# A change to a kernel

A Trainium2 kernel in raw Bass. Each change is traced through the code before it is run; then its result is given, and at the end why.

## The kernel

This version passes the check below. Parts that the changes do not touch are left out, as marked.

~~~python
from contextlib import ExitStack
import concourse.bass as bass
from concourse import mybir
ALU = mybir.AluOpType
ACT = mybir.ActivationFunctionType
F32 = mybir.dt.float32
BF16 = mybir.dt.bfloat16
AX_X = mybir.AxisListType.X
P = 128
NB, C, IMG = 16, 64, 32
S = IMG * IMG
HALF = S // 2
PAIRS = NB // 2
EPS = 1e-5
DMA = 16
# ... lines 16 to 24 left out
def layer_norm_phase(nc, sem, x_d, gain, shift, mean_m, out_d):
    with ExitStack() as ctx:
        sb = lambda name, shape, dt=F32: ctx.enter_context(nc.sbuf_tensor(name, shape, dt))
# ... lines 28 to 31 left out
        xn = sb("ln_xn", [P, FLIGHT, S])
# ... lines 33 to 36 left out
        consts_in, eps_set, mean_done, xc_done, sq_done, var_done, ln_done, rstd_done, xhat_done, xn_done, xn_free = (
            sem(f"ln_{n}") for n in ("consts_in", "eps_set", "mean_done", "xc_done", "sq_done", "var_done",
                                     "ln_done", "rstd_done", "xhat_done", "xn_done", "xn_free"))
        x_in = [sem(f"ln_x_in{n}") for n in range(FLIGHT // 2)]
        stored = [sem(f"ln_stored{n}") for n in range(FLIGHT // 2)]
# ... lines 42 to 46 left out
        def _(sp):
            def load(i, u):
                sp.wait_ge(xc_done, FLIGHT * i + u + 1)
                sp.dma_start(x[:, u, :], xv[bass.ds(FLIGHT * i + u, 1)].rearrange("a p s -> (a p) s")).then_inc(x_in[u // 2], DMA)
# ... lines 51 to 117 left out
def attention_phase(nc, sem, xn_d, wqkvT, ident_bf, attn_d):
# ... lines 119 to 136 left out
        found, at = [], 0
# ... lines 138 to 157 left out
        same = [u for u in UNITS[stage] if (u[1] == "max") == is_max]
# ... lines 159 to 162 left out
        at = UNITS[stage].index(unit)
# ... lines 164 to 170 left out
    with ExitStack() as ctx:
        sb = lambda name, shape, dt=F32: ctx.enter_context(nc.sbuf_tensor(name, shape, dt))
        ps = lambda name, shape: ctx.enter_context(nc.psum_tensor(name, shape, F32))
        xn = sb("at_xn", [P, S])
        w = sb("at_w", [P, 3 * INNER])
        ident = sb("at_ident", [P, P], BF16)
# ... lines 177 to 181 left out
        KH = sb("at_KH", [P, 2, S], BF16)
# ... lines 183 to 200 left out
        def hs(h):
            return slice(h * HALF, (h + 1) * HALF)
# ... lines 203 to 219 left out
        def _(sp):
# ... lines 221 to 223 left out
            def load_x(b):
                for rows in (slice(0, C), slice(C, P)):
                    sp.dma_start(xn[rows, :], xn_d[bass.ds(b, 1)].rearrange("a c s -> (a c) s")).then_inc(xn_in, DMA)
# ... lines 227 to 381 left out
        def _(act):
# ... lines 383 to 389 left out
            def period(grp, par, stage):
                for s in range(STEPS):
                    half, kb = divmod(s, KB)
                    if stage != "lead":
# ... lines 394 to 397 left out
                        for pair in range(2):
                            act.wait_ge(sc_ready, 2 * (STEPS * grp + s) + pair + 1)
                            two = slice(2 * pair, 2 * pair + 2)
# ... lines 401 to 494 left out
def feed_forward_conv_phase(nc, sem, attn_d, x_d, wpT, b_proj, g2, beta2, w1T, b1, w2T, b2, mean_m,
# ... lines 496 to 498 left out
    M = FF // P
    PADDED = IMG + 2
    KH = 3
    with ExitStack() as ctx:
        sb = lambda name, shape, dt=F32: ctx.enter_context(nc.sbuf_tensor(name, shape, dt))
# ... lines 504 to 507 left out
        cw = sb("fc_cw", [P, 2, 2 * KH, C])
        cols = sb("fc_cols", [P, 12])
# ... lines 510 to 524 left out
        res = sb("fc_res", [P, 2, S])
# ... lines 526 to 531 left out
            sem(f"fc_{n}") for n in ("cleared", "eps_set", "first_in", "consts_in", "vectors_in", "bn_ln", "bn_inv", "bn_tmp", "bn_done", "proj_done", "y_done",
                                     "mean_done", "yc_done", "sq_done", "var_done", "ln_done", "rstd_done", "xhat_done",
                                     "yn_done", "ff1_done", "relu_done", "ff2_done", "y2_done", "pad1_first", "pad1_second",
                                     "conv1_done", "c1_done", "pad2_second",
                                     "conv2_done", "res_done", "out_done", "out_free", "total_done"))
        in_sem = [sem(f"fc_in{u}") for u in range(2)]
        stored = [sem(f"fc_stored{u}") for u in range(2)]
# ... lines 539 to 544 left out
        def hs(h):
            return slice(h * HALF, (h + 1) * HALF)
# ... lines 547 to 563 left out
        def _(sp):
            sp.dma_start(wp[:], wpT.rearrange("(g p) c -> p g c", p=P)).then_inc(first_in, DMA)
            sp.dma_start(mm[:], mean_m).then_inc(first_in, DMA)
            def load(i, u):
                sp.wait_ge(y_done, 2 * i + u + 1)
                sp.wait_ge(proj_done, 2 * i + u + 1)
                for b in range(2):
                    for g in range(GROUPS):
                        sp.dma_start(att[:, u, b, g, :], av[bass.ds(2 * i + u, 1), b, g].rearrange("a q s -> (a q) s"))\
                            .then_inc(in_sem[u], DMA)
                sp.dma_start(x[:, u, :], xv[bass.ds(2 * i + u, 1)].rearrange("a p s -> (a p) s")).then_inc(in_sem[u], DMA)
# ... lines 575 to 587 left out
        def _(pe):
# ... lines 589 to 594 left out
            def conv(dst, src, n, u, h):
                for t in range(2 * KH):
                    y0, x0 = h * IMG // 2 + t % KH, 2 * (t // KH)
                    for b in range(2):
                        m = nc.tensor.matmul(dst[u][rows(b), hs(h)], cw[:, n, t, :],
                                             src[:, u, b, y0:y0 + IMG // 2, x0:x0 + IMG],
                                             start=(t == 0), stop=(t == 2 * KH - 1))
                return m
# ... lines 603 to 662 left out
        def _(act):
# ... lines 664 to 675 left out
            def deviations_and_hidden(i, u):
# ... lines 677 to 680 left out
                for t in range(2 * M):
                    act.wait_ge(ff1_done, (2 * i + u) * 2 * M + t + 1)
                    nc.scalar.activation(hid[:, u, t // M, t % M, :], (B, A)[t % 2][u][:], ACT.Relu,
                                         bias=b1c[:, t % M:t % M + 1]).then_inc(relu_done, 1)
# ... lines 685 to 714 left out
        def _(dve):
# ... lines 716 to 719 left out
            for n in range(2):
                nc.vector.memset(cw[C:P, n, KH:, :], 0.0).then_inc(cleared, 1)
            nc.vector.memset(total[:], 0.0).then_inc(total_done, 2)
            for n in range(2):
                dve.wait_ge(bn_inv, n + 1)
                k = 4 * n
                nc.vector.tensor_tensor(bn[:, k + 1:k + 2], bn[:, k + 1:k + 2], cols[:, k + 4:k + 5], ALU.mult).then_inc(bn_tmp, 1)
                dve.wait_ge(bn_tmp, 2 * n + 1)
                nc.vector.tensor_tensor(bn[:, k + 3:k + 4], bn[:, k + 1:k + 2], cols[:, k + 6:k + 7], ALU.mult).then_inc(bn_tmp, 1)
                dve.wait_ge(bn_tmp, 2 * n + 2)
                nc.vector.tensor_tensor(bn[:, k + 2:k + 3], cols[:, k + 5:k + 6], bn[:, k + 3:k + 4],
                                        ALU.subtract).then_inc(bn_done, 1)
            dve.wait_ge(bn_done, 2)
            def add_x(i, u):
                dve.wait_ge(proj_done, 2 * i + u + 3)
                nc.vector.scalar_tensor_tensor(out=y[:, u, :], in0=A[u][:], scalar=cols[:, 0:1], in1=x[:, u, :],
                                               op0=ALU.add, op1=ALU.add).then_inc(y_done, 1)
            def centre(i, u):
                dve.wait_ge(mean_done, 2 * i + u + 1)
                nc.vector.tensor_tensor(yc[:, u, :], y[:, u, :], B[u][:], ALU.subtract).then_inc(yc_done, 1)
            def scale(i, u):
                dve.wait_ge(rstd_done, 2 * i + u + 1)
                nc.vector.tensor_tensor(yn[:, u, :], yc[:, u, :], rstd[:, u, :], ALU.mult).then_inc(xhat_done, 1)
                dve.wait_ge(xhat_done, 2 * i + u + 1)
                nc.vector.tensor_scalar(yn[:, u, :], yn[:, u, :], cols[:, 1:2], cols[:, 2:3], ALU.mult, ALU.add)\
                    .then_inc(yn_done, 1)
            def add_y(i, u):
                dve.wait_ge(ff2_done, 2 * i + u + 1)
                nc.vector.scalar_tensor_tensor(out=y2[:, u, :], in0=B[u][:], scalar=cols[:, 3:4],
                                               in1=y[:, u, :], op0=ALU.add, op1=ALU.add).then_inc(y2_done, 1)
# ... lines 750 to 758 left out
            def a_pass(back, front):
# ... lines 760 to 769 left out
                nc.vector.scalar_tensor_tensor(out=res[:, u, :], in0=B[u][:], scalar=bn[:, 5:6],
                                               in1=y2[:, u, :], op0=ALU.mult, op1=ALU.add).then_inc(res_done, 1)
# ... lines 772 to 775 left out
                nc.vector.tensor_tensor(total[:], total[:], acc[:, u:u + 1], ALU.add).then_inc(total_done, 1)
# ... lines 777 to 780 left out
        def _(pool):
            pool.sem_inc(out_free, 2)
            for n, v in enumerate(vectors):
                pool.dma_start(cols[:, n:n + 1], for_both_images(v)).then_inc(vectors_in, DMA)
            for m in range(M):
                pool.dma_start(b1c[:, m:m + 1], b1[m * P:(m + 1) * P].rearrange("(p o) -> p o", o=1)).then_inc(vectors_in, DMA)
            for pad in (pad1, pad2):
                nc.gpsimd.memset(pad[:], 0.0).then_inc(cleared, 1)
            with pool.Fori(0, ROUNDS) as i:
                for u in range(2):
                    pool.wait_ge(out_done, 2 * i + u + 1)
                    pool.dma_start(ov[bass.ds(2 * i + u, 1)].rearrange("a p s -> (a p) s"), out[:, u, :]).then_inc(stored[u], DMA)
                    pool.wait_ge(stored[u], (i + 1) * DMA)
                    pool.sem_inc(out_free, 1)
def whitening_phase(nc, sem, x_d, total, pair_m, mask_m, ident_m, centred, wm):
    NC, ITERATIONS = 16, 5
    ROUNDS = PAIRS // 2
    with ExitStack() as ctx:
        sb = lambda name, shape, dt=F32: ctx.enter_context(nc.sbuf_tensor(name, shape, dt))
        pm = sb("wh_pair", [P, P])
        mask = sb("wh_mask", [P, P])
        ident = sb("wh_ident", [P, P])
# ... lines 803 to 812 left out
        diag = sb("wh_diag", [P, P])
# ... lines 814 to 817 left out
        consts_in, mean_sum, mean_done, xc_done, kept, turned_done, xt_done, gram_part, gram_done, pe_step, dve_step, act_step = (
            sem(f"wh_{n}") for n in ("consts_in", "mean_sum", "mean_done", "xc_done", "kept", "turned_done",
                                     "xt_done", "gram_part", "gram_done", "pe_step", "dve_step", "act_step"))
# ... lines 821 to 824 left out
        def _(sp):
            sp.dma_start(pm[:], pair_m).then_inc(consts_in, DMA)
            sp.dma_start(mask[:], mask_m).then_inc(consts_in, DMA)
            sp.dma_start(ident[:], ident_m).then_inc(consts_in, DMA)
# ... lines 829 to 833 left out
        def _(pe):
            pe.wait_ge(consts_in, 3 * DMA)
            nc.tensor.matmul(small[:, 0:1], pm[:], total[:], start=True, stop=True).then_inc(mean_sum, 1)
            pe.sem_inc(turned_done, 2)
            with pe.Fori(0, ROUNDS) as i:
                for u in range(2):
                    pe.wait_ge(xc_done, 2 * i + u + 3)
                    pe.wait_ge(xt_done, 2 * i + u + 1)
                    for k in range(S // P):
                        m = nc.tensor.transpose(turned[u][:, k * P:(k + 1) * P], xc[:, u, k * P:(k + 1) * P], ident[:])
# ... lines 844 to 863 left out
        def _(act):
            nc.scalar.preload_act_table_set("natural_log_exp_and_others")
            act.sem_inc(xt_done, 2)
            act.sem_inc(kept, 2)
            with act.Fori(0, ROUNDS) as i:
                for u in range(2):
                    act.wait_ge(xc_done, 2 * i + u + 3)
                    nc.scalar.activation(centred[:, bass.ds(2 * i + u, 1), :].rearrange("p a s -> p (a s)"), xc[:, u, :],
                                         ACT.Copy).then_inc(kept, 1)
                    act.wait_ge(turned_done, 2 * i + u + 3)
                    act.wait_ge(gram_done, 2 * i + u + 1)
                    nc.scalar.activation(xt[:, u, :], turned[u][:], ACT.Copy).then_inc(xt_done, 1)
# ... lines 876 to 880 left out
        def _(dve):
            nc.vector.memset(gram[:], 0.0).then_inc(gram_done, 2)
            dve.wait_ge(mean_sum, 1)
            nc.vector.tensor_scalar(mean[:], small[:, 0:1], 1.0 / (NB * S), None, ALU.mult).then_inc(mean_done, 1)
            dve.wait_ge(mean_done, 1)
            dve.sem_inc(xc_done, 2)
            with dve.Fori(0, ROUNDS) as i:
                for u in range(2):
# ... lines 889 to 891 left out
                    nc.vector.tensor_scalar(xc[:, u, :], x[:, u, :], mean[:, 0:1], None, ALU.subtract).then_inc(xc_done, 1)
                for u in range(2):
                    dve.wait_ge(gram_part, 2 * i + u + 1)
                    dve.wait_ge(gram_done, 2 * i + u + 2)
                    nc.vector.tensor_tensor(gram[:], gram[:], product[u][:], ALU.add).then_inc(gram_done, 1)
            dve.wait_ge(gram_done, PAIRS + 2)
            nc.vector.tensor_tensor(gram[:], gram[:], mask[:], ALU.mult).then_inc(dve_step, 1)
# ... lines 899 to 901 left out
            nc.vector.scalar_tensor_tensor(out=sigma[:], in0=small[:], scalar=1.0 / (NB * S), in1=mask[:],
                                           op0=ALU.mult, op1=ALU.mult).then_inc(dve_step, 1)
            dve.wait_ge(dve_step, 3)
            nc.vector.scalar_tensor_tensor(out=sigma[:], in0=ident[:], scalar=EPS, in1=sigma[:],
                                           op0=ALU.mult, op1=ALU.add).then_inc(dve_step, 1)
            dve.wait_ge(dve_step, 4)
            nc.vector.tensor_tensor(diag[:], sigma[:], ident[:], ALU.mult).then_inc(dve_step, 1)
            dve.wait_ge(dve_step, 5)
            nc.vector.tensor_reduce(col[:, 0:1], diag[:], AX_X, ALU.add).then_inc(dve_step, 1)
# ... lines 911 to 913 left out
            nc.vector.tensor_scalar(sn[:], sigma[:], col[:, 1:2], None, ALU.mult).then_inc(dve_step, 1)
            nc.vector.tensor_copy(pw[0][:], ident[:]).then_inc(dve_step, 1)
            for n in range(ITERATIONS):
# ... lines 917 to 920 left out
                nc.vector.tensor_scalar(half_q[:], small[:], 0.5, None, ALU.mult).then_inc(dve_step, 1)
                dve.wait_ge(dve_step, 12 + 4 * n)
                nc.vector.scalar_tensor_tensor(out=pw[0][:], in0=pw[0][:], scalar=1.5, in1=half_q[:],
                                               op0=ALU.mult, op1=ALU.subtract).then_inc(dve_step, 1)
            dve.wait_ge(dve_step, 9 + 4 * ITERATIONS)
            dve.wait_ge(act_step, 2)
            nc.vector.tensor_scalar(wm[:], pw[0][:], col[:, 3:4], None, ALU.mult).then_inc(dve_step, 1)
            dve.wait_ge(dve_step, 10 + 4 * ITERATIONS)
def whiten_norm_phase(nc, sem, x, wm, weight, bias, ln_w, ln_b, mean_m, xw_d, xn_d):
    ROUNDS = PAIRS // FLIGHT
    with ExitStack() as ctx:
        sb = lambda name, shape, dt=F32: ctx.enter_context(nc.sbuf_tensor(name, shape, dt))
        xw = sb("wn_xw", [P, FLIGHT, S])
# ... lines 934 to 936 left out
        xn = sb("wn_xn", [P, FLIGHT, S])
        mm = sb("wn_mean_m", [P, P])
        cols = sb("wn_cols", [P, 4])
# ... lines 940 to 945 left out
        stored = [sem(f"wn_stored{n}") for n in range(FLIGHT // 2)]
# ... lines 947 to 950 left out
        def _(sp):
            for n, v in enumerate((weight, bias, ln_w, ln_b)):
                sp.dma_start(cols[:, n:n + 1], for_both_images(v)).then_inc(consts_in, DMA)
            sp.dma_start(mm[:], mean_m).then_inc(consts_in, DMA)
            for dst in (xw_d, xn_d):
                sp.dma_start(dst[NB], x[0:C, 0, :]).then_inc(filled, DMA)
            sp.wait_ge(filled, 2 * DMA)
        @block.tensor
        def _(pe):
            pe.wait_ge(consts_in, 5 * DMA)
            with pe.Fori(0, ROUNDS) as i:
                for n, (src, done) in enumerate(((x, white_done), (xw, mean_done), (sq, var_done))):
                    for u in range(FLIGHT):
# ... lines 964 to 970 left out
                        for h in range(2):
                            hs = slice(h * HALF, (h + 1) * HALF)
                            m = nc.tensor.matmul(bank[u][:, hs], (wm if n == 0 else mm)[:], moving[:, hs], start=True, stop=True)
                        m.then_inc(done, 1)
        @block.scalar
        def _(act):
            nc.scalar.preload_act_table_set("natural_log_exp_and_others")
            act.wait_ge(eps_set, 1)
            act.sem_inc(ln_done, FLIGHT)
            with act.Fori(0, ROUNDS) as i:
# ... lines 981 to 983 left out
                for u in range(FLIGHT):
                    act.wait_ge(var_done, FLIGHT * i + u + 1)
                    nc.scalar.activation(rstd[:, u, :], bank[u][:], ACT.Ln, bias=eps[:]).then_inc(ln_done, 1)
# ... lines 987 to 989 left out
        def _(dve):
            nc.vector.memset(eps[:], EPS).then_inc(eps_set, 1)
            dve.wait_ge(consts_in, 5 * DMA)
            with dve.Fori(0, ROUNDS) as i:
                for u in range(FLIGHT):
                    dve.wait_ge(white_done, FLIGHT * i + u + 1)
                    dve.wait_ge(free, FLIGHT * i + u + 1)
                    nc.vector.tensor_scalar(xw[:, u, :], bank[u][:], cols[:, 0:1], cols[:, 1:2], ALU.mult, ALU.add)\
                        .then_inc(xw_done, 1)
                for u in range(FLIGHT):
                    dve.wait_ge(mean_done, FLIGHT * i + u + 1)
                    nc.vector.tensor_tensor(xc[:, u, :], xw[:, u, :], bank[u][:], ALU.subtract).then_inc(xc_done, 1)
                for u in range(FLIGHT):
                    dve.wait_ge(rstd_done, FLIGHT * i + u + 1)
                    nc.vector.tensor_tensor(xn[:, u, :], xc[:, u, :], rstd[:, u, :], ALU.mult).then_inc(xhat_done, 1)
                    dve.wait_ge(xhat_done, FLIGHT * i + u + 1)
                    nc.vector.tensor_scalar(xn[:, u, :], xn[:, u, :], cols[:, 2:3], cols[:, 3:4], ALU.mult, ALU.add)\
                        .then_inc(xn_done, 1)
        @block.gpsimd
        def _(pool):
            pool.sem_inc(free, FLIGHT)
            with pool.Fori(0, ROUNDS) as i:
                for u in range(FLIGHT):
                    pool.wait_ge(xn_done, FLIGHT * i + u + 1)
                    for dst, src in ((xw_d, xw), (xn_d, xn)):
                        pool.dma_start(view(dst)[bass.ds(FLIGHT * i + u, 1)].rearrange("a p s -> (a p) s"), src[:, u, :])\
                            .then_inc(stored[u // 2], DMA)
                    if u % 2:
                        pool.wait_ge(stored[u // 2], 4 * (i + 1) * DMA)
                        pool.sem_inc(free, 2)
def state_space_phase(nc, sem, xn_d, xw_d, w_inT, conv_w, conv_b, w_xT, w_dtT, b_dt, a_log, d_p, w_outT,
                      select_m, ident_m, rows_d, out_d):
    DI, KC = conv_w.shape
    N = a_log.shape[1]
    R = w_dtT.shape[0]
    assert DI == P and 2 * N == 32
    DEPTH = 4
    SLOTS = 8
    B_LEAD = 6
    assert N % DEPTH == 0 and N % SLOTS == 0
    with ExitStack() as ctx:
        sb = lambda name, shape, dt=F32: ctx.enter_context(nc.sbuf_tensor(name, shape, dt))
        ps = lambda name: ctx.enter_context(nc.psum_tensor(name, [P, S], F32))
        w_in = sb("ss_w_in", [P, 2 * DI])
        cw = sb("ss_cw", [P, KC])
        cols = sb("ss_cols", [P, 3])
        w_x = sb("ss_w_x", [P, 2 * N + R])
        w_dt = sb("ss_w_dt", [P, DI])
        a_neg = sb("ss_a", [P, N])
# ... lines 1039 to 1048 stand in the diff
        bc_rest = sb("ss_bc_rest", [2 * N, S])
        bc_mid = sb("ss_bc_mid", [2 * N, S], BF16)
        dt = sb("ss_dt", [P, S])
        soft = [sb(f"ss_soft{n}", [P, S]) for n in range(2)]
        lin = sb("ss_lin", [P, S])
        delta = sb("ss_delta", [P, 2, S])
        du = sb("ss_du", [P, 2, S])
        brow = sb("ss_brow", [N, 2, S])
        bsb = sb("ss_bsb", [P, SLOTS, S])
# ... lines 1058 to 1073 stand in the diff
        def hs(h):
            return slice(h * HALF, (h + 1) * HALF)
        TURN = 3
        LEAD = DEPTH - 2
        AT_X, AT_CONV, AT_Z, AT_BC, AT_REST, AT_MID, AT_DT, AT_LOW, AT_DELTA = 3, 4, 8, 9, 10, 11, 12, 12, 13
        def loop_steps(b, par):
            return [(b, par, n) for n in range(TURN, N)] + [(b + 1, 1 - par, n) for n in range(TURN)]
        def ahead(b, par, n, k):
            return (b, par, n + k) if n + k < N else (b + 1, 1 - par, n + k - N)
        @block.sync
        def _(sp):
            def load(dst, src, b, done):
# ... lines 1086 to 1093 stand in the diff
            sp.dma_start(w_x[:, 0:2 * N], w_xT[:, R:]).then_inc(consts_in, DMA)
            sp.dma_start(w_x[:, 2 * N:], w_xT[:, 0:R]).then_inc(consts_in, DMA)
            sp.dma_start(w_dt[2 * N:2 * N + R, :], w_dtT).then_inc(consts_in, DMA)
            sp.dma_start(a_neg[:], a_log).then_inc(consts_in, DMA)
            sp.dma_start(w_out[:], w_outT).then_inc(consts_in, DMA)
            sp.dma_start(select[:], select_m).then_inc(consts_in, DMA)
            sp.dma_start(ident[:], ident_m).then_inc(consts_in, DMA)
            def store(b):
                sp.wait_ge(res_done, b + 2)
                sp.dma_start(out_d[bass.ds(b, 1)].rearrange("a c s -> (a c) s"), res[:]).then_inc(stored, DMA)
            def write_rows(b, par):
                sp.wait_ge(brow_done, b + 1)
                sp.dma_start(rows_d[par], brow[:, par, :]).then_inc(rows_out, DMA)
            def spread_b(b, par, n):
                if n == 0:
                    sp.wait_ge(rows_out, (b + 2) * DMA)
                if isinstance(b, int) and b == 0:
                    if n >= SLOTS:
                        sp.wait_ge(drive_done, n - SLOTS + 1 + DEPTH)
                else:
                    sp.wait_ge(drive_done, b * N + n - SLOTS + 1 + DEPTH)
                sp.dma_start(bsb[:, n % SLOTS, :], rows_d[par, n:n + 1, :].broadcast_to([P, S])).then_inc(b_in[n % SLOTS], DMA)
            def step(b, par, n):
                if n == AT_REST:
                    write_rows(b + 1, 1 - par)
# ... lines 1119 to 1125 stand in the diff
            load(xw[:, 0, :], xw_d, 0, xw_in)
            write_rows(0, 0)
            for n in range(B_LEAD):
                spread_b(0, 0, n)
            for n in range(TURN):
                step(0, 0, n)
            with sp.Fori(0, NB // 2) as j:
                for g in range(2):
                    for now in loop_steps(2 * j + g, g):
                        step(*now)
                    between(2 * j + g, g)
            sp.wait_ge(stored, (NB + 1) * DMA)
            sp.wait_ge(xw_in, (NB + 1) * DMA)
            sp.wait_ge(rows_out, (NB + 2) * DMA)
            for b_slot in b_in:
# ... lines 1141 to 1159 stand in the diff
                    for h in range(2):
                        m = nc.tensor.matmul(aux[0:2 * N + R, hs(h)], w_x[:], u_in[:, par, hs(h)], start=True, stop=True)
                else:
                    pe.wait_ge(dt_done, b + 1)
                    pe.wait_ge(brow_done, b + 1)
                    rows = slice(2 * N, 2 * N + R)
                    for h in range(2):
                        m = nc.tensor.matmul(aux[:, hs(h)], w_dt[rows, :], dt[rows, hs(h)], start=True, stop=True)
                m.then_inc(aux_ready, 1)
            pe.sem_inc(y_ready, DEPTH)
            def spread(dst, first, b, par, n):
                for h in range(2):
                    m = nc.tensor.matmul(dst[:, hs(h)], select[:, first + n, :], bc[0:3 * 2 * N, par, hs(h)],
                                         start=True, stop=True)
                return m
# ... lines 1175 to 1183 stand in the diff
                    pe.wait_ge(low_done, b + 1)
                pe.wait_ge(seen_done, b * N + n + 1)
                spread(Cp, N, b, par, n).then_inc(c_ready, 1)
# ... lines 1187 to 1196 stand in the diff
                if n:
                    add_state(0, 0, n - 1)
            with pe.Fori(0, NB // 2) as j:
                for g in range(2):
                    b = 2 * j + g
                    before = (b, g, TURN - 1)
                    for now in loop_steps(b, g):
                        step(*now)
# ... lines 1205 to 1229 stand in the diff
                act.wait_ge(rows_out, b * DMA)
                nc.scalar.activation(brow[:, par, :], aux[0:N, :], ACT.Copy).then_inc(brow_done, 1)
            def middles(b, par):
                act.wait_ge(rest_done, b + 1)
                nc.scalar.activation(bc_mid[:], bc_rest[:], ACT.Copy).then_inc(mid_done, 1)
                nc.scalar.activation(bc[2 * N:4 * N, par, :], bc_rest[:], ACT.Copy).then_inc(mid_done, 1)
            def softplus(b):
# ... lines 1237 to 1259 stand in the diff
                for h in range(2):
                    if not (isinstance(b, int) and b == 0 and n == 0):
                        if h == 0:
                            act.wait_ge(first_half_done, b * N + n)
                        else:
                            act.wait_ge(state_done, b * N + n + DEPTH)
                    nc.scalar.activation(decay[:, hs(h)], delta[:, par, hs(h)], ACT.Exp, scale=a_neg[:, n:n + 1])\
# ... lines 1267 to 1278 stand in the diff
                    middles(b + 1, 1 - par)
                if n == AT_DT:
                    softplus(b + 1)
            make_decay(0, 0, 0)
            for n in range(TURN):
                step(0, 0, n)
            with act.Fori(0, NB // 2) as j:
                for g in range(2):
                    for now in loop_steps(2 * j + g, g):
# ... lines 1288 to 1335 stand in the diff
                dve.wait_ge(decay_done, 2 * (b * N + n) + 1)
                nc.vector.tensor_tensor_scan(now[:, hs(0)], decay[:, hs(0)], drive[:, n % DEPTH, hs(0)], 0.0,
                                             ALU.mult, ALU.add).then_inc(first_half_done, 1)
                dve.wait_ge(first_half_done, b * N + n + 1)
                dve.wait_ge(decay_done, 2 * (b * N + n) + 2)
                nc.vector.tensor_tensor_scan(now[:, hs(1)], decay[:, hs(1)], drive[:, n % DEPTH, hs(1)], now[:, HALF - 1:HALF],
                                             ALU.mult, ALU.add).then_inc(state_done, 1)
            def see(b, par, n):
                dve.wait_ge(state_done, b * N + n + 1 + DEPTH)
                dve.wait_ge(c_ready, b * N + n + 1)
                dve.wait_ge(y_ready, b * N + n + 1)
                nc.vector.tensor_tensor(seen[:, n % DEPTH, :], state[:, n % 2, :], Cp[:], ALU.mult).then_inc(seen_done, 1)
# ... lines 1348 to 1374 stand in the diff
            with dve.Fori(0, NB // 2) as j:
                for g in range(2):
                    b = 2 * j + g
                    for now in loop_steps(b, g):
                        scan(*now)
                        see(*now)
                        if now[2] < TURN:
                            finish(b, g, now[2])
                        else:
                            prepare(b + 1, 1 - g, now[2])
        @block.gpsimd
        def _(pool):
            pool.sem_inc(drive_done, DEPTH)
            def make_drive(b, par, n):
                if n == 0:
                    pool.wait_ge(du_done, b + 1)
# ... lines 1391 to 1402 stand in the diff
            for n in range(TURN):
                step(0, 0, n)
            with pool.Fori(0, NB // 2) as j:
                for g in range(2):
# ... lines 1407 to 1412 stand in the diff
    with ExitStack() as ctx:
        def sem(name):
            return ctx.enter_context(nc.semaphore(name))
        def scratch(name, shape):
            return nc.dram_tensor(name, shape, F32, kind="Internal").ap()
        xn_d = scratch("scratch_xn", [NB, C, S])
        attn_d = scratch("scratch_attn", [NB, INNER, S])
        x2_d = scratch("scratch_x2", [NB, C, S])
        xw_d = scratch("scratch_xw", [NB + 1, C, S])
        xm_d = scratch("scratch_xm", [NB + 1, C, S])
# ... lines 1423 to 1426 left out
        layer_norm_phase(nc, sem, x, a["L0_conv_g1"], a["L0_conv_beta1"], a["mean_m"], xn_d)
        attention_phase(nc, sem, xn_d, a["L0_conv_w_qkv"], a["ident_bf"], attn_d)
# ... lines 1429 to 1432 left out
        with nc.sbuf_tensor("x_centred", [P, PAIRS, S], F32) as centred:
            whitening_phase(nc, sem, x2_d, total, a["pair_m"], a["mask_m"], a["ident"], centred, wm)
            whiten_norm_phase(nc, sem, centred, wm, a["L2_conv_weight"], a["L2_conv_bias"], a["L3_conv_ln_w"],
                              a["L3_conv_ln_b"], a["mean_m"], xw_d, xm_d)
        state_space_phase(nc, sem, xm_d, xw_d, a["L3_conv_W_in"], a["L3_conv_conv_w"], a["L3_conv_conv_b"],
                          a["L3_conv_W_x"], a["L3_conv_W_dt"], a["L3_conv_b_dt"], a["L3_conv_A_log"], a["L3_conv_Dp"],
                          a["L3_conv_W_out"], a["select_m"], a["ident"], rows_d, out.rearrange("n c h w -> n c (h w)"))
def kernel(**inputs):
# ... lines 1441 to 1448 left out
    for name in ("L1_conv_w1", "L1_conv_w2"):
        arrays[name] = arrays[name].transpose(1, 2, 3, 0).reshape(C, 9, C)
    for name in ("L2_conv_weight", "L2_conv_bias"):
        arrays[name] = arrays[name].reshape(C)
    eye = np.eye(P, dtype=np.float32)
    arrays["ident"] = eye
    arrays["ident_bf"] = eye.astype(ml_dtypes.bfloat16)
    arrays["mean_m"] = np.kron(np.eye(2), np.full((C, C), 1.0 / C)).astype(np.float32)
    arrays["pair_m"] = np.kron(np.ones((2, 2)), np.eye(C)).astype(np.float32)
# ... lines 1458 to 1465 left out
    out = nc.dram_tensor("out", (NB, C, IMG, IMG), F32, kind="ExternalOutput").ap()
# ... lines 1467 to 1469 left out
~~~

## The check

Each version is built for the chip and then run in the instruction-level simulator with its race detector on. The run must end, and the outputs must be finite and agree with the reference within bounds. A version can fail by a data race, a semaphore race, a deadlock, NaN or inf, wrong values, a read of memory that it has not written, or a refusal by the build. The simulator fills memory that was never written with NaN and refuses most reads of bytes that still belong to an earlier tile.

## Change 1, to the kernel above

~~~diff
--- before.py
+++ after.py
@@ -1039,10 +1039,12 @@
         w_out = sb("ss_w_out", [P, C])
         select = sb("ss_select", [3 * 2 * N, 2 * N, P], BF16)
         ident = sb("ss_ident", [P, P])
-        xn = sb("ss_xn", [P, S])
+        w_taps = sb("ss_w_taps", [P, 2, DI])
+        w_plain = sb("ss_w_plain", [P, C])
+        diag = sb("ss_diag", [P, KC + 1, P])
+        xn = sb("ss_xn", [P, S + KC - 1])
         xw = sb("ss_xw", [C, 2, S])
-        xpad = sb("ss_xpad", [P, KC - 1 + S])
-        cv = [sb(f"ss_cv{n}", [P, S]) for n in range(2)]
+        pre = sb("ss_pre", [P, S])
         u_in = sb("ss_u_in", [P, 2, S])
         gate = sb("ss_gate", [P, 2, S])
         bc = sb("ss_bc", [P, 2, S], BF16)
@@ -1058,16 +1060,17 @@
         drive = sb("ss_drive", [P, DEPTH, S])
         state = sb("ss_state", [P, 2, S])
         seen = sb("ss_seen", [P, DEPTH, S])
-        yv = [sb(f"ss_yv{n}", [P, S]) for n in range(2)]
+        yv = sb("ss_yv", [P, S])
         res = sb("ss_res", [C, S])
         aux, decay, Cp, Y = ps("ss_aux"), ps("ss_decay"), ps("ss_C"), ps("ss_Y")
-        (cleared, consts_in, a_exp, a_set, xn_in, xw_in, aux_ready, xpad_done, conv_step, u_done, gate_done, hi_done, rest_done,
-         mid_done, low_done, abs_done, exp_done, soft_done, lin_done, delta_done, du_done, brow_done, rows_out, c_ready,
+        (cleared, consts_in, a_exp, a_set, xn_in, xw_in, aux_ready, pre_done, plain_ready, plain_done, diag_done, taps_ready, taps_done, u_done, w_in_done, gate_done, hi_done, rest_done,
+         mid_done, low_done, abs_done, exp_done, soft_done, relu_done, delta_done, du_done, brow_done, rows_out, c_ready,
          first_half_done, decay_done, drive_done, state_done, seen_done, y_ready, y_step, out_ready, res_done, stored, dt_done) = (
             sem(f"ss_{n}") for n in (
-                "cleared", "consts_in", "a_exp", "a_set", "xn_in", "xw_in", "aux_ready", "xpad_done", "conv_step", "u_done",
+                "cleared", "consts_in", "a_exp", "a_set", "xn_in", "xw_in", "aux_ready", "pre_done", "plain_ready", "plain_done", "diag_done", "taps_ready", "taps_done",
+                "u_done", "w_in_done",
                 "gate_done", "hi_done", "rest_done", "mid_done", "low_done", "abs_done", "exp_done", "soft_done",
-                "lin_done", "delta_done", "du_done", "brow_done", "rows_out", "c_ready", "first_half_done", "decay_done", "drive_done",
+                "relu_done", "delta_done", "du_done", "brow_done", "rows_out", "c_ready", "first_half_done", "decay_done", "drive_done",
                 "state_done", "seen_done", "y_ready", "y_step", "out_ready", "res_done", "stored", "dt_done"))
         b_in = [sem(f"ss_b_in{n}") for n in range(SLOTS)]
         block = ctx.enter_context(nc.Block())
@@ -1086,8 +1089,12 @@
                 sp.dma_start(dst, src[bass.ds(b, 1)].rearrange("a c s -> (a c) s")).then_inc(done, DMA)
             sp.sem_inc(stored, DMA)
             sp.sem_inc(rows_out, DMA)
-            sp.dma_start(w_in[0:C, :], w_inT).then_inc(xn_in, DMA)
-            load(xn[0:C, :], xn_d, 0, xn_in)
+            def load_x(b):
+                load(xn[0:C, KC - 1:], xn_d, b, xn_in)
+                load(xn[C:P, KC - 2:KC - 2 + S], xn_d, b, xn_in)
+            sp.dma_start(w_in[0:C, :], w_inT).then_inc(w_in_done, DMA)
+            sp.wait_ge(cleared, 1)
+            load_x(0)
             sp.dma_start(cw[:], conv_w).then_inc(consts_in, DMA)
             for n, v in enumerate((conv_b, b_dt, d_p)):
                 sp.dma_start(cols[:, n:n + 1], v.rearrange("(c o) -> c o", o=1)).then_inc(consts_in, DMA)
@@ -1119,7 +1126,7 @@
                 spread_b(*ahead(b, par, n, B_LEAD))
                 if n == TURN:
                     sp.wait_ge(gate_done, b + 1)
-                    load(xn[0:C, :], xn_d, b + 1, xn_in)
+                    load_x(b + 1)
             def between(b, par):
                 store(b)
                 load(xw[:, 1 - par, :], xw_d, b + 1, xw_in)
@@ -1141,19 +1148,30 @@
                 sp.wait_ge(b_slot, 2 * NB * DMA)
         @block.tensor
         def _(pe):
-            pe.wait_ge(cleared, 3)
+            pe.wait_ge(consts_in, 11 * DMA)
+            pe.wait_ge(w_in_done, DMA)
+            nc.tensor.matmul(aux[:, 0:C], w_in[0:C, 0:DI], ident[0:C, 0:C], start=True, stop=True).then_inc(plain_ready, 1)
+            pe.wait_ge(plain_done, 1)
+            pe.wait_ge(diag_done, KC + 1)
+            for k in range(KC):
+                m = nc.tensor.matmul(Cp[0:C, k * DI:(k + 1) * DI], w_plain[:], diag[:, k, :], start=True, stop=True)
+            m.then_inc(taps_ready, 1)
+            pe.wait_ge(taps_done, 2)
             def unit(b, par, k):
                 if k == 0:
-                    pe.wait_ge(xn_in, (b + 2) * DMA)
+                    pe.wait_ge(xn_in, (b + 1) * 2 * DMA)
                     if not isinstance(b, int):
                         pe.wait_ge(res_done, b)
-                        pe.wait_ge(lin_done, b)
+                        pe.wait_ge(relu_done, b)
                     for h in range(2):
-                        m = nc.tensor.matmul(aux[:, hs(h)], w_in[:, 0:DI], xn[:, hs(h)], start=True, stop=True)
+                        for k in range(KC // 2):
+                            m = nc.tensor.matmul(aux[:, hs(h)], w_taps[:, k, :], xn[:, h * HALF + 2 * k:(h + 1) * HALF + 2 * k],
+                                                 start=(k == 0), stop=(k == KC // 2 - 1))
                 elif k == 1:
-                    pe.wait_ge(xpad_done, b + 1)
+                    pe.wait_ge(pre_done, b + 1)
                     for h in range(2):
-                        m = nc.tensor.matmul(aux[:, hs(h)], w_in[:, DI:2 * DI], xn[:, hs(h)], start=True, stop=True)
+                        m = nc.tensor.matmul(aux[:, hs(h)], w_in[0:C, DI:2 * DI], xn[0:C, KC - 1 + h * HALF:KC - 1 + (h + 1) * HALF],
+                                             start=True, stop=True)
                 elif k == 2:
                     pe.wait_ge(gate_done, b + 1)
                     pe.wait_ge(u_done, b + 1)
@@ -1175,9 +1193,11 @@
             def add_state(b, par, n):
                 pe.wait_ge(seen_done, b * N + n + 2)
                 if n == 0:
-                    pe.wait_ge(y_step, 2 * b + 1)
+                    pe.wait_ge(y_step, b + 1)
+                    for h in range(2):
+                        nc.tensor.matmul(Y[:, hs(h)], diag[:, KC, :], u_in[:, par, hs(h)], start=True, stop=False)
                 for h in range(2):
-                    m = nc.tensor.matmul(Y[:, hs(h)], ident[:], seen[:, n % DEPTH, hs(h)], start=(n == 0), stop=(n == N - 1))
+                    m = nc.tensor.matmul(Y[:, hs(h)], ident[:], seen[:, n % DEPTH, hs(h)], start=False, stop=(n == N - 1))
                 m.then_inc(y_ready, 1)
             def step(b, par, n):
                 if n == 0:
@@ -1187,10 +1207,7 @@
                 for at, k in ((AT_X, 0), (AT_Z, 1), (AT_BC, 2), (AT_DT, 3)):
                     if n == at:
                         unit(b + 1, 1 - par, k)
-            for k in range(2):
-                unit(0, 0, k)
-            pe.wait_ge(consts_in, 11 * DMA)
-            for k in range(2, 4):
+            for k in range(4):
                 unit(0, 0, k)
             for n in range(TURN):
                 step(0, 0, n)
@@ -1205,25 +1222,27 @@
                         add_state(*before)
                         before = now
                         if now[2] == 1:
-                            pe.wait_ge(y_step, 2 * b + 3)
-                            pe.wait_ge(lin_done, b + 2)
+                            pe.wait_ge(y_step, b + 2)
+                            pe.wait_ge(relu_done, b + 2)
+                            pe.wait_ge(xw_in, (b + 1) * DMA)
                             for h in range(2):
-                                m = nc.tensor.matmul(aux[0:C, hs(h)], w_out[:], yv[1][:, hs(h)], start=True, stop=True)
+                                nc.tensor.matmul(aux[0:C, hs(h)], w_out[:], yv[:, hs(h)], start=True, stop=False)
+                                m = nc.tensor.matmul(aux[0:C, hs(h)], ident[0:C, 0:C], xw[:, g, hs(h)], start=False, stop=True)
                             m.then_inc(out_ready, 1)
         @block.scalar
         def _(act):
             def take_x(b):
                 act.wait_ge(aux_ready, 4 * b + 1)
-                act.wait_ge(conv_step, KC * b + 1)
-                nc.scalar.activation(xpad[:, KC - 1:], aux[:], ACT.Copy).then_inc(xpad_done, 1)
+                nc.scalar.activation(pre[:], aux[:], ACT.Identity, bias=cols[:, 0:1]).then_inc(pre_done, 1)
             def gates(b, par):
                 act.wait_ge(aux_ready, 4 * b + 2)
                 nc.scalar.activation(gate[:, par, :], aux[:], ACT.Silu).then_inc(gate_done, 1)
-                act.wait_ge(conv_step, KC * (b + 1) + 1)
-                nc.scalar.activation(u_in[:, par, :], cv[1][:], ACT.Silu).then_inc(u_done, 1)
+                act.wait_ge(pre_done, b + 1)
+                nc.scalar.activation(u_in[:, par, :], pre[:], ACT.Silu).then_inc(u_done, 1)
                 nc.scalar.preload_act_table_set("natural_log_exp_and_others")
-            def take_dt(b):
+            def take_dt(b, par):
                 act.wait_ge(aux_ready, 4 * b + 3)
+                nc.scalar.activation(bc[0:2 * N, par, :], aux[0:2 * N, :], ACT.Copy).then_inc(hi_done, 1)
                 nc.scalar.activation(dt[2 * N:2 * N + R, :], aux[2 * N:2 * N + R, :], ACT.Copy).then_inc(dt_done, 1)
             def take_b(b, par):
                 act.wait_ge(rest_done, b + 1)
@@ -1237,23 +1256,33 @@
                 act.wait_ge(aux_ready, 4 * b + 4)
                 if not isinstance(b, int):
                     act.wait_ge(delta_done, b)
-                nc.scalar.activation(lin[:], aux[:], ACT.Identity, bias=cols[:, 1:2]).then_inc(lin_done, 1)
-                act.wait_ge(lin_done, b + 1)
-                nc.scalar.activation(soft[0][:], lin[:], ACT.Abs).then_inc(abs_done, 1)
+                nc.scalar.activation(soft[0][:], aux[:], ACT.Abs, bias=cols[:, 1:2]).then_inc(abs_done, 1)
+                nc.scalar.activation(lin[:], aux[:], ACT.Relu, bias=cols[:, 1:2]).then_inc(relu_done, 1)
                 act.wait_ge(abs_done, b + 1)
                 nc.scalar.activation(soft[0][:], soft[0][:], ACT.Exp, scale=-1.0).then_inc(exp_done, 1)
                 act.wait_ge(exp_done, b + 1)
                 nc.scalar.activation(soft[1][:], soft[0][:], ACT.Ln, bias=1.0).then_inc(soft_done, 1)
+            act.wait_ge(plain_ready, 1)
+            nc.scalar.activation(w_plain[:], aux[:, 0:C], ACT.Copy).then_inc(plain_done, 1)
+            act.wait_ge(taps_ready, 1)
+            for n in range(2):
+                nc.scalar.activation(w_taps[n * C:(n + 1) * C, :, :],
+                                     Cp[0:C, 0:KC * DI].rearrange("c (k two d) -> c two k d", two=2, d=DI)[:, n, :, :], ACT.Copy)\
+                    .then_inc(taps_done, 1)
+            act.wait_ge(consts_in, 11 * DMA)
             take_x(0)
             gates(0, 0)
-            act.wait_ge(consts_in, 11 * DMA)
             nc.scalar.activation(a_neg[:], a_neg[:], ACT.Exp).then_inc(a_exp, 1)
-            take_dt(0)
+            take_dt(0, 0)
             act.wait_ge(rest_done, 1)
             nc.scalar.activation(brow[:, 0, :], aux[0:N, :], ACT.Copy).then_inc(brow_done, 1)
             middles(0, 0)
             softplus(0)
             act.wait_ge(a_set, 1)
+            def take_out(b):
+                act.wait_ge(out_ready, b + 1)
+                act.wait_ge(stored, (b + 1) * DMA)
+                nc.scalar.activation(res[:], aux[0:C, :], ACT.Copy).then_inc(res_done, 1)
             def make_decay(b, par, n):
                 if n == 0:
                     act.wait_ge(delta_done, b + 1)
@@ -1267,12 +1296,14 @@
                         .then_inc(decay_done, 1)
             def step(b, par, n):
                 make_decay(*ahead(b, par, n, 1))
+                if n == 2 and not isinstance(b, int):
+                    take_out(b - 1)
                 if n == AT_X:
                     take_x(b + 1)
                 if n == AT_Z:
                     gates(b + 1, 1 - par)
                 if n == AT_BC:
-                    take_dt(b + 1)
+                    take_dt(b + 1, 1 - par)
                 if n == AT_REST:
                     take_b(b + 1, 1 - par)
                 if n == AT_MID:
@@ -1288,48 +1319,21 @@
                         step(*now)
         @block.vector
         def _(dve):
-            nc.vector.memset(w_in[C:P, :], 0.0).then_inc(cleared, 1)
-            nc.vector.memset(xn[C:P, :], 0.0).then_inc(cleared, 1)
-            nc.vector.memset(xpad[:, 0:KC - 1], 0.0).then_inc(cleared, 1)
+            nc.vector.memset(xn[:], 0.0).then_inc(cleared, 1)
             dve.wait_ge(consts_in, 11 * DMA)
             dve.sem_inc(y_step, 1)
             dve.sem_inc(state_done, DEPTH)
             dve.sem_inc(seen_done, 1)
             dve.sem_inc(res_done, 1)
-            dve.sem_inc(conv_step, 1)
-            def conv(b, k):
-                dve.wait_ge(conv_step, KC * b + k + 1)
-                if k == 0:
-                    dve.wait_ge(xpad_done, b + 1)
-                    if not isinstance(b, int):
-                        dve.wait_ge(u_done, b)
-                    nc.vector.tensor_scalar(cv[0][:], xpad[:, 0:S], cw[:, 0:1], cols[:, 0:1], ALU.mult, ALU.add)\
-                        .then_inc(conv_step, 1)
-                else:
-                    nc.vector.scalar_tensor_tensor(out=cv[k % 2][:], in0=xpad[:, k:k + S], scalar=cw[:, k:k + 1],
-                                                   in1=cv[1 - k % 2][:], op0=ALU.mult, op1=ALU.add).then_inc(conv_step, 1)
-            def high(b, par):
-                dve.wait_ge(aux_ready, 4 * b + 3)
-                nc.vector.tensor_copy(bc[0:2 * N, par, :], aux[0:2 * N, :]).then_inc(hi_done, 1)
+            for k in range(KC + 1):
+                nc.vector.tensor_scalar(diag[:, k, :], ident[:], cw[:, k:k + 1] if k < KC else cols[:, 2:3], None, ALU.mult)\
+                    .then_inc(diag_done, 1)
             def take_rest(b, par):
                 dve.wait_ge(hi_done, b + 1)
                 nc.vector.tensor_tensor(bc_rest[:], aux[0:2 * N, :], bc[0:2 * N, par, :], ALU.subtract).then_inc(rest_done, 1)
-            def low(b, par):
-                dve.wait_ge(mid_done, 2 * b + 2)
-                nc.vector.tensor_tensor(bc[4 * N:6 * N, par, :], bc_rest[:], bc_mid[:], ALU.subtract).then_inc(low_done, 1)
-            def steps_of(b, par):
-                dve.wait_ge(soft_done, b + 1)
-                nc.vector.scalar_tensor_tensor(out=delta[:, par, :], in0=lin[:], scalar=0.0, in1=soft[1][:],
-                                               op0=ALU.max, op1=ALU.add).then_inc(delta_done, 1)
-                dve.wait_ge(delta_done, b + 1)
-            for k in range(KC):
-                conv(0, k)
             dve.wait_ge(a_exp, 1)
             nc.vector.tensor_scalar(a_neg[:], a_neg[:], -1.0, None, ALU.mult).then_inc(a_set, 1)
-            high(0, 0)
             take_rest(0, 0)
-            low(0, 0)
-            steps_of(0, 0)
             def scan(b, par, n):
                 dve.wait_ge(drive_done, b * N + n + 1 + DEPTH)
                 now = state[:, n % 2, :]
@@ -1348,27 +1352,10 @@
             def finish(b, par, n):
                 if n == 0:
                     dve.wait_ge(y_ready, (b + 1) * N + DEPTH)
-                    nc.vector.scalar_tensor_tensor(out=yv[0][:], in0=u_in[:, par, :], scalar=cols[:, 2:3], in1=Y[:],
-                                                   op0=ALU.mult, op1=ALU.add).then_inc(y_step, 1)
-                    dve.wait_ge(y_step, 2 * b + 2)
-                    nc.vector.tensor_tensor(yv[1][:], yv[0][:], gate[:, par, :], ALU.mult).then_inc(y_step, 1)
-                if n == 2:
-                    dve.wait_ge(out_ready, b + 1)
-                    dve.wait_ge(stored, (b + 1) * DMA)
-                    dve.wait_ge(xw_in, (b + 1) * DMA)
-                    nc.vector.tensor_tensor(res[:], xw[:, par, :], aux[0:C, :], ALU.add).then_inc(res_done, 1)
+                    nc.vector.tensor_tensor(yv[:], gate[:, par, :], Y[:], ALU.mult).then_inc(y_step, 1)
             def prepare(b, par, n):
-                for k in range(KC):
-                    if n == AT_CONV + k:
-                        conv(b, k)
-                if n == AT_BC:
-                    high(b, par)
                 if n == AT_REST:
                     take_rest(b, par)
-                if n == AT_LOW:
-                    low(b, par)
-                if n == AT_DELTA:
-                    steps_of(b, par)
             for n in range(TURN):
                 scan(0, 0, n)
                 see(0, 0, n)
@@ -1391,12 +1378,19 @@
                 pool.wait_ge(b_in[n % SLOTS], (N // SLOTS * b + n // SLOTS + 1) * DMA)
                 pool.wait_ge(state_done, b * N + n + 1)
                 nc.gpsimd.tensor_tensor(drive[:, n % DEPTH, :], du[:, par, :], bsb[:, n % SLOTS, :], ALU.mult).then_inc(drive_done, 1)
+            def low(b, par):
+                pool.wait_ge(mid_done, 2 * b + 2)
+                nc.gpsimd.tensor_tensor(bc[4 * N:6 * N, par, :], bc_rest[:], bc_mid[:], ALU.subtract).then_inc(low_done, 1)
             def make_du(b, par):
+                pool.wait_ge(soft_done, b + 1)
+                pool.wait_ge(relu_done, b + 1)
+                nc.gpsimd.tensor_tensor(delta[:, par, :], lin[:], soft[1][:], ALU.add).then_inc(delta_done, 1)
                 pool.wait_ge(delta_done, b + 1)
                 pool.wait_ge(u_done, b + 1)
                 nc.gpsimd.tensor_tensor(du[:, par, :], delta[:, par, :], u_in[:, par, :], ALU.mult).then_inc(du_done, 1)
             def step(b, par, n):
                 make_drive(*ahead(b, par, n, LEAD))
+            low(0, 0)
             make_du(0, 0)
             for n in range(LEAD):
                 make_drive(0, 0, n)
@@ -1407,6 +1401,8 @@
                     b = 2 * j + g
                     for now in loop_steps(b, g):
                         step(*now)
+                        if now[2] == AT_LOW:
+                            low(b + 1, 1 - g)
                         if now[2] == AT_DELTA:
                             make_du(b + 1, 1 - g)
 def conv_transformer_ssm(nc, a, out):
~~~

### Trace

1. Hunks, all in `state_space_phase`.
- Buffers: adds `w_taps` [P,2,DI], `w_plain` [P,C], `diag` [P,KC+1,P], `pre`; widens `xn` to S+KC-1; drops `xpad`, `cv`; `yv` becomes one tile.
- Semaphores: adds `pre_done`, `plain_ready`, `plain_done`, `diag_done`, `taps_ready`, `taps_done`, `w_in_done`, `relu_done`; drops `xpad_done`, `conv_step`, `lin_done`.
- SP: `load_x` loads two shifted copies; `w_in` counts on `w_in_done`; waits `cleared`.
- PE: a prologue builds taps in `aux` and `Cp`; unit 0 is the convolution; `add_state` adds a Dp matmul into `Y`; the output group adds `xw`.
- ACT: `pre`, the high copy into `bc`, Abs and Relu from `aux`, prologue copies, `take_out`.
- DVE: clears `xn`, builds `diag`, loses `conv`, `high`, `low`, `steps_of` and the `res` add.
- Pool: gains `low` and the `delta` add.

2. Are the convolution values right? KC is not printed; the old chain ended in `cv[1]` and `w_taps` has two slots, which fits KC=4. `w_in[0:C,0:DI].T @ ident[0:C,0:C]` gives `w_plain[d,c]`. Then `w_plain.T @ diag[k]` is `W[c,d]*cw[d,k]`, over 4*128=512 columns, one bank of `Cp`. The rearrange `(k two d)` puts tap 2k+n on row half n. The top rows hold `xn[j]=x[j-3]`, the bottom rows `x[j-2]`. At column t+2k the top reads x[t+2k-3] with tap 2k, the bottom x[t+2k+1-3] with tap 2k+1. The old form was `xpad[t+k]`=proj[t+k-3]. They agree. The highest column read is 1025, inside 1027. The pads come from `memset(xn[:])`, and SP waits `cleared` 1 before `load_x(0)`. Unit 1 reads from column 3, which is x[0].

3. Does `xn_in` count correctly? There are two DMAs per image, so the waits are 32 for b=0, 64 for b=1, 544 for b=16. `load_x(b+1)` waits `gate_done` b+1, which follows units 0 and 1 of image b, so no later load fills an earlier count. Image 16 exists in the NB+1 scratch. `consts_in` gets cw, three columns and seven more loads: 11.

4. Is the prologue ordered? `aux[:,0:C]` goes PE, `plain_ready`, ACT, `plain_done`. `Cp` goes `taps_ready`, two copies, `taps_done` 2, which PE awaits before unit 0 and any `spread`. `diag_done` 5 covers all five `diag` writes, made after `consts_in`. This chain has no cycle.

5. Do ACT and DVE meet in a PSUM bank after unit 2? Before the change, ACT's `dt` copy ran beside DVE's `high`. Now the order on ACT is the `bc` copy (`hi_done`), then the `dt` copy of `aux[32:32+R]`. DVE's `take_rest` reads `aux[0:32]` after `hi_done` and can overlap that `dt` copy. The Trainium skill, "PSUM — Partial Sum Buffer", states that two engines in different quadrants of one bank run clean. Partitions 0-31 and 32 upward differ, so no collision arises. The `brow` copy waits `rest_done`. Unit 3 waits `dt_done` and `brow_done`, and through them `rest_done`.

6. Is `aux` free before each overwrite? Unit 1 waits `pre_done`. Unit 2 waits `gate_done`. The output group of image b waits `relu_done` b+2, the softplus of image b+1; for b=0 that is 2. Abs also reads `aux` and signals only `abs_done`. The same page states that the ScalarE queue is strict FIFO; Abs is issued directly before Relu with the same length, so Relu's completion is taken to cover Abs's read. Unit 0 called with image b+1 waits `res_done` b+1, which with the preset 1 is `take_out(b-1)`. `take_out(b)` raises it to b+2, but at loop b, step (b,3), the latest output group issued is image b-1's, at (b,1). For b=1 the wait is 2, `take_out(0)`. Unit(1) passes on the preset and `relu_done` 1. Loop indices are registers, so the waits are emitted.

7. Is `pre` rewritten under its reader? `take_x(b+1)` writes after the Silu read in `gates(b)` on the same engine. Its wait `aux_ready` 4(b+1)+1 follows unit 2 of image b, which waited `u_done` b+1. That closes it.

8. Is `Y` handled correctly? At n=0 PE waits `y_step` b+1: 1 for b=0 (preset), 2 for b=1 (`finish(0)` has read `Y`). Each half is its own bank, opened by the `diag[:,KC,:]` matmul with `start=True`; later matmuls accumulate. The sum is Dp*u plus states, then times `gate`, as before. `u_in[par]` was awaited at unit 2. It is rewritten in `gates(b+2)` after `aux_ready` from later PE matmuls. `yv` is rewritten in `finish(b+1)` after `y_ready` from matmuls issued after output group b. `gate[par]` is rewritten behind unit 1 of b+2, after PE waited `y_step` b+2.

9. Is `xw` safe? PE waits `xw_in` (b+1)*16. `between(b)` loads image b+1 only after `store(b)` waited `res_done` b+2, which follows `out_ready` b+1, so the wait and the read of the other slot precede it. For b=15, `take_out(15)` runs at step (16,2) and `res_done` reaches 17. `res` is rewritten only after `stored` (b+1)*16.

10. Which waits left with the DVE blocks? `low` keeps `mid_done` 2b+2. Its reads of `bc_rest` and `bc_mid` for image b must precede `take_rest(b+1)` and `middles(b+1)`. DVE has by then waited `c_ready` for image b, and PE waited `low_done` b+1 at (b,0). `bc[par]` rows are rewritten after unit 2 of b+2, behind the spreads of b. `lin` and `soft[1]` are guarded by `delta_done` b in `softplus`. `delta[par]` written for b+2 follows `soft_done`, later on ACT than the decays of b and gated through PE waits on `seen_done`. Softplus equals relu plus ln(1+exp(-|x|)), unchanged. Pool waits `delta_done` before `du`.

11. Are the Pool operands legal? `low` reads SBUF partitions 0-31 and writes bf16 at 64-95. The inputs share a start partition. The Trainium skill, "GPSIMD Engine Reference", gives each core its own 16 partitions for elementwise work and does not say whether an output may start elsewhere. This stays a risk, not a finding. No Pool operand is in PSUM.

12. Can the new order deadlock? Pool reaches `low(b+1)` after drive (b,14), which needs state (b,10); `middles` sits at ACT step 11, needing `take_rest` at DVE step 10. `make_du` needs `softplus` at ACT step 12, behind decay (b,13), needing state 12 and PE unit 3 at step 12, needing seen 11. Drives through (b,15) are issued earlier. `take_out` at ACT step (b+1,2) follows decay (b+1,3), needing state (b+1,2), whose drive came at Pool step (b+1,0). PE's output group at (b+1,1) needs nothing later. SP has spread rows to (b+1,8) before `store(b)`. Every wait is met.

13. No certain fault appears. The riskiest new access is the output matmul overwriting `aux` after Abs, closed by `pe.wait_ge(relu_done, b + 2)` and ScalarE order. The partition-shifted Pool write is next. The forecast is a pass.

Verdict before the run: it passes the check (chance of passing: 62 in 100).

### Result

The version failed with a data race.

~~~text
RaceCondition: Serialization hazard (Pool instruction with Q7 core 0 writing SBUF partitions 64-79 then Pool instruction with Q7 core 4 writing SBUF partitions 64-79): the earlier instruction is Pool instruction #310 and engine Pool is only synchronized with Pool instructions through #309 when the current instruction issues; two Q7 cores both reading, or both writing, the same 16 SBUF partitions at the same time can corrupt data and hang the Pool engine (seen on trn2 hardware). Make the Pool engine wait for the earlier instruction's completion before it issues the current one.
Earlier instruction:
I-12332 :  PL TensorTensor wait:S[ss_mid_done]>=2 out=[dt.bfloat16@ss_bc_set+131072:[[2048, 32], [1, 1024]]] in=[dt.float32@ss_bc_rest_set:[[1024, 32], [1, 1024]], dt.bfloat16@ss_bc_mid_set:[[1024, 32], [1, 1024]]] op=AluOpType.subtract  update:S[ss_low_done]++1
Current instruction:
I-12335 :  PL TensorTensor wait:S[ss_relu_done]>=1 out=[dt.float32@ss_delta_set:[[2048, 128], [1, 1024]]] in=[dt.float32@ss_lin_set:[[1024, 128], [1, 1024]], dt.float32@ss_soft1_set:[[1024, 128], [1, 1024]]] op=AluOpType.add  update:S[ss_delta_done]++1
~~~

## Trying a fix

Instruction I-12332 is `low(0, 0)`, which the change moved to Pool: its output `bc[4 * N:6 * N, ...]` starts at partition 64, so cores counted from there put core 0 on partitions 64-79. I-12335 is the 128-partition `delta` add in `make_du`, where core 4 owns 64-79. `make_du` waits for `soft_done` and `relu_done`, neither of which follows `low_done`, so both cores may write there together. In the loop the slip has two sides: the drive (b,14) is issued just before `low(b + 1, 1 - g)`, and the drive (b,15) just after. A repair that keeps `low` on Pool with its output at partition 64 must fence it on both sides, with Pool waits or explicit drains. After it, `low_done` b+1 serves every caller; before it, `drive_done` b*16+12+2+1+4 counts all drives through (b,14). The move to Pool stays.

~~~diff
--- before.py
+++ after.py
@@ -1382,4 +1382,5 @@
                 pool.wait_ge(mid_done, 2 * b + 2)
                 nc.gpsimd.tensor_tensor(bc[4 * N:6 * N, par, :], bc_rest[:], bc_mid[:], ALU.subtract).then_inc(low_done, 1)
+                pool.wait_ge(low_done, b + 1)
             def make_du(b, par):
                 pool.wait_ge(soft_done, b + 1)
@@ -1403,4 +1404,5 @@
                         step(*now)
                         if now[2] == AT_LOW:
+                            pool.wait_ge(drive_done, b * N + AT_LOW + LEAD + 1 + DEPTH)
                             low(b + 1, 1 - g)
                         if now[2] == AT_DELTA:
~~~

Both new waits count increments of Pool instructions already issued, so neither can close a cycle, and later increments of either semaphore come after the wait. The prologue needs only the second fence, since no drive precedes `low(0, 0)` in this phase. The run stopped in the prologue, so a hidden fault in the loop is the main risk: `aux` passing between PE and ACT, or a value. The recounted waits there hold, which favours a pass. Chance of passing: 80 in 100.

The patched version passed the check.

The run confirms the two waits together; neither was tested alone, and the patched version was not run on a chip. The patch cures the fault with real completion order: `low` stays on Pool but gives up its overlap with drives (b,14) and (b,15) and with the first `delta` add. That the side before `low` would fail by itself rests on the code, not on a run. The other printed Pool arithmetic starts its operands at partition 0.

## Why change 1 failed

Two Q7 cores may not both write, or both read, the same 16 partitions at once, even in different tensors. The message gives that rule, and the Trainium skill, "GPSIMD Engine Reference", states that consecutive Pool instructions are no barrier between cores. Before the change `low` ran on DVE, and the printed Pool arithmetic in this phase started at partition 0, so each core kept to its own partitions. The message reports corruption and hangs seen on trn2.

The trace in hindsight. Step 11 reached the instruction and stopped: "This stays a risk, not a finding." It asked only whether the shifted output was legal, not which core writes it or what the neighbouring Pool instructions write there. Its premise of fixed partitions per core fails here, because cores are counted from the operand's start partition. Step 10 followed `low` only against readers and writers of its own tensors, so a conflict between disjoint tensors could not show.

The page that step 11 cited warns that Pool cores run ahead of each other, and the printed code showed `low_done` awaited only on PE. That was enough to ask which core writes partitions 64-95, and whether Pool waits before its next instruction.

Step 6 took Relu's completion to cover Abs's read from queue order, which the page states as FIFO, not as completion order. Its conclusion holds by another chain in the printed code: PE's wait on `y_step` b+2 follows `scan` of (b+1,0) on DVE, whose drive follows `soft_done` b+2, and ACT waited `abs_done` b+2 before the Exp and Ln that lead to it. The counts in steps 2, 3, 8, 9 and 12 hold.

To carry over. When an instruction is moved onto GpSimd, count the cores from the start partition of each operand, and do the same for the Pool instructions that may run beside it. Where two different cores would both read, or both write, the same 16 partitions, even in different tensors, Pool must be ordered after the earlier instruction's completion, by a wait of its own, through other semaphores or by an explicit drain, before it issues the later one.
